# A change to a kernel

A Trainium2 kernel in raw Bass. Each change is traced through the code before it is run; then its result is given, and at the end why.

## The inputs

From the reference program:

~~~python
kernel_name = 'mk_gnn_ffn_d2_gnn_r16_f707b8'
~~~

The reference program's inputs, by name, type and shape:

~~~text
x: float32 [3125, 256]
src: int32 [100000]
dst: int32 [100000]
edge_attr_64: float32 [100000, 64]
L0_gnn_W1: float32 [320, 512]
L0_gnn_b1: float32 [512]
L0_gnn_W2: float32 [512, 256]
L0_gnn_b2: float32 [256]
L0_ffn_gate_w: float32 [256, 16]
L0_ffn_gate_b: float32 [16]
L0_ffn_w1: float32 [16, 256, 512]
L0_ffn_w2: float32 [16, 256, 512]
L0_ffn_w3: float32 [16, 512, 256]
L1_gnn_W: float32 [256, 256]
L1_gnn_b: float32 [256]
L1_ffn_attention_mask: float32 [8, 1, 1, 256]
L1_ffn_wr: float32 [256, 1]
L1_ffn_br: float32 [1]
L1_ffn_w1: float32 [256, 1024]
L1_ffn_b1: float32 [1024]
L1_ffn_w2: float32 [1024, 256]
L1_ffn_b2: float32 [256]
~~~

## The kernel

This version passes the check below. Parts that the changes do not touch are left out, as marked.

~~~python
from contextlib import ExitStack
import concourse.bass as bass
from concourse import mybir
ALU = mybir.AluOpType
ACT = mybir.ActivationFunctionType
AX = mybir.AxisListType
F32 = mybir.dt.float32
BF16 = mybir.dt.bfloat16
F16 = mybir.dt.float16
I32 = mybir.dt.int32
U32 = mybir.dt.uint32
N = 3125
NT = 25
D = 256
# ... lines 15 to 20 left out
SLP = 1920
# ... lines 22 to 24 left out
KR = 126
# ... lines 26 to 32 left out
NX = 16
HID = 512
NS = 64
# ... lines 36 to 43 left out
RG = 4
NAB = 8
AB0 = 2
NEV = 4
OHR = 8
# ... lines 49 to 54 stand in the diff
GROUPS = [list(range(a, min(a + 4, NT))) for a in range(0, NT, 4)]
COMB = [list(range(a, min(a + 2, NT))) for a in range(0, NT, 2)]
# ... lines 57 to 59 left out
NGR = len(GROUPS)
PASSES = [list(range(0, 10)), list(range(10, 19)), list(range(19, 25))]
PAIRS = [[p[i:i + 2] for i in range(0, len(p), 2)] for p in PASSES]
ALL_PAIRS = [pr for p in PAIRS for pr in p]
# ... lines 64 to 71 stand in the diff
        self.arena, self.at = arena, at
    def __call__(self, shape, dt=F32):
# ... lines 74 to 77 left out
        assert self.at + words <= HB, (self.at, words)
        v = self.arena[:, self.at:self.at + words]
        self.at += words
# ... lines 81 to 89 left out
class Lane:
    def __init__(self, e):
        self.e, self.got, self.n, self.at = e, {}, {}, None
    def wait_ge(self, sem, val):
        if val > self.got.get(sem.name, 0):
            self.e.wait_ge(sem, val)
            self.got[sem.name] = val
    def done(self, ins, sem):
        ins.then_inc(sem, 1)
        self.n[sem.name] = self.n.get(sem.name, 0) + 1
        self.at = (sem, self.n[sem.name])
        return self.at
    def hold(self):
        if self.at:
            self.wait_ge(*self.at)
def bc(ap, axis, n):
    v = ap.unsqueeze(axis)
    shape = list(v.shape)
    shape[axis] = n
    return v.broadcast_to(shape)
# ... lines 110 to 123 left out
def program(nc, x, src, dst, attr, gW1, gb1, gW2, gb2, gate_w, gate_b, ew1, ew2, ew3,
            cW, cb, amask, wr, br, fw1, fb1, fw2, fb2, out):
    ctx = ExitStack()
    with ctx:
        def sb(name, shape, dt=F32):
            return ctx.enter_context(nc.sbuf_tensor(name, shape, dt))
# ... lines 130 to 133 left out
        PS = [ctx.enter_context(nc.psum_tensor(f"ps{i}", [128, 512], F32)) for i in range(8)]
        X = sb("X", [128, NT, D])
        XB = sb("XB", [128, NT, D])
        ident = sb("ident", [128, 128])
        iof = sb("iof", [128, 128])
        iop = sb("iop", [128, 1])
        tri = sb("tri", [128, 128])
        ones = sb("ones", [128, 128])
        padc = sb("padc", [128, 1])
# ... lines 143 to 151 left out
        b2g = sb("b2g", [128, D])
        gw = sb("gw", [128, 2, NX])
        gb = sb("gb", [128, NX])
        cWT = sb("cWT", [128, 2, D])
        cbr = sb("cbr", [128, D])
        wrr = sb("wrr", [128, D])
        brr = sb("brr", [128, 1])
        fb1c = sb("fb1c", [128, 8])
        fb2r = sb("fb2r", [128, D])
# ... lines 161 to 167 left out
        top = sb("top", [128, NT, 2])
        tok_in = sb("tok_in", [128, NS], U32)
        epsc = sb("epsc", [128, 1])
        neg1 = sb("neg1", [1, PADS], I32)
        io16 = sb("io16", [128, NX])
        io25 = sb("io25", [128, NT])
        iob25 = sb("iob25", [128, NT], BF16)
# ... lines 175 to 180 stand in the diff
        gf = sb("gf", [128, 1], I32)
        gst = sb("gst", [128, 1])
        cf = sb("cf", [128, 7], I32)
# ... lines 184 to 188 left out
        cidx = sb("cidx", [128, NSB], U32)
# ... lines 190 to 192 left out
        yidx = sb("yidx", [128, KT], U32)
        tab = sb("tab", [128, 8, 15], I32)
# ... lines 195 to 198 left out
        ei = sb("ei", [128, NS], I32)
        newx = sb("newx", [128, NS], I32)
        tok_out = sb("tok_out", [128, NS], U32)
        arena = sb("arena", [128, HB])
        xt_d = nc.dram_tensor("xt_scr", [NT * 128, D], F32).ap()
        y2_d = nc.dram_tensor("y2_scr", [NT * 256, D], F32).ap()
        a_d = nc.dram_tensor("a_scr", [SL * 75 * 128], F16).ap()
        xh_d = nc.dram_tensor("xh_scr", [NT * 128, D], F32).ap()
# ... lines 207 to 211 left out
        ca = Cut(arena)
        azf = ca([512])
# ... lines 214 to 217 left out
        ca = Cut(arena, early + NQ * 65)
# ... lines 219 to 233 left out
        Di = Cut(arena, ca.at)([GE], I32)
        Df = Cut(arena, ca.at + GE)([GE])
# ... lines 236 to 242 left out
        TOP = HB - 3 * SLP
        io16j = Cut(arena, TOP - SLP // 2)([SLP], F16)
        assert ca.at <= TOP - SLP // 2
        ca = Cut(arena, TOP)
        Hg = ca([NSB, 128], I32)
        Dg = ca([NSB, 128], I32)
        Sg = ca([NSB, 128], I32)
        carry = Cut(arena, TOP - SLP // 2)([2, 65])
        cmpc = Cut(arena, TOP)([2, SLP], F16)
        prod = Cut(arena, TOP + SLP)([SLP])
        ub = Cut(arena, TOP + 2 * SLP)([SLP])
        Cf = Dg.bitcast(F32)
        Bf = Sg.bitcast(F32)
        ca = Cut(arena, 10240)
        cWn = ca([2, D])
        weights_at = ca.at
        assert early + NQ * 65 <= weights_at
# ... lines 260 to 291 stand in the diff
        yb = ca([4, D])
        ca2 = Cut(arena, ca.at)
        W3 = Cut(arena, 3072)([NW, 4, D])
        ca = Cut(arena)
        xsb = ca([4, D])
        xT = ca([2, D])
        hs = ca([HID])
        hid = ca([2, HID])
        assert ca.at <= 3072
# ... lines 301 to 307 stand in the diff
        ev3 = ew3.rearrange("e (k p) n -> p (e k) n", p=128)
        ohc = ca2([4 * OHR, 75, 2], BF16)
        ohb = ca2([4 * OHR, 128, 2], BF16)
        ohb_end = ca2.at
# ... lines 312 to 314 left out
        ca = Cut(arena)
# ... lines 316 to 318 left out
        assert HB - NAB * 640 + AB0 * 640 >= ohb_end
        gr = Cut(arena, ca.at)([RG * 2, 512])
        CT2 = ca([2, 2, 256])
        cz = ca([2, D])
        jk = ca([D])
        wsum = ca([NT])
        wm = ca([NT])
        ca = Cut(arena)
        XT3 = ca([2, 2, 512])
        HT3 = ca([8, 512])
        xg = ca([NR, D])
        ohr = ca([8, 128, 4], BF16)
        x3g = ca([NR, D])
        yz = ca([2, D])
# ... lines 333 to 357 left out
        st_dp, st_dc, st_zero, ld_D, ld_DS = (sem(n) for n in ("st_dp", "st_dc", "st_zero", "ld_D", "ld_DS"))
# ... lines 359 to 365 left out
        st_ys = sems("st_ys", 4)
        ld_g = sems("ld_g", RG)
# ... lines 368 to 370 left out
        g_iota = sem("g_iota")
# ... lines 372 to 385 left out
        def sync_program(eng):
# ... lines 387 to 395 left out
            e.wait_ge(g_iota, 1)
# ... lines 397 to 408 left out
            for d_, s_ in ((dc_d, dst), (sc_d, src)):
# ... lines 410 to 412 left out
                e.wait_ge(g_iota, 3)
                eng.dma_start(row(d_[NE:CH * 128]), padt[:, 0:CH * 128 - NE]).then_inc(st_dc, 16)
            e.wait_ge(v_goff, 1)
            for k in range(NQ):
                e.wait_ge(p_seg, k - RA + 1)
# ... lines 418 to 424 stand in the diff
                a, b = g[0], g[-1] + 1
                e.wait_ge(a_xh1, b)
                eng.dma_start(xt_d[a * 128:b * 128, :].rearrange("(t p) d -> p t d", p=128), XB[:, a:b, :]).then_inc(st_xt, 16)
            def expert_weights(i):
                s, m = i % NW, lane_slot(i)
                e.wait_ge(v_once, V_EI)
                e.wait_ge(v_once, V_SLOT)
                e.wait_ge(p_h2, i - NW + 1)
                fresh = eng.value_load(newx[0:1, m:m + 1], min_val=0, max_val=1)
                with eng.If(fresh):
                    r = eng.value_load(ei[0:1, m:m + 1], min_val=0, max_val=NX - 1)
                    eng.dma_start(W1[:, s, :, :], ev1[:, bass.ds(r * 2, 2), :]).then_inc(ld_e1[s], 16)
                    r = eng.value_load(ei[0:1, m:m + 1], min_val=0, max_val=NX - 1)
# ... lines 438 to 444 left out
                with eng.If(fresh):
                    r = eng.value_load(ei[0:1, m:m + 1], min_val=0, max_val=NX - 1)
# ... lines 447 to 473 left out
            for i in range(NS + 1):
                while i < NS and 2 * (m + 1) <= before_slot(i, 0):
                    adjacency_out(m)
                    m += 1
                if i and i - 1 + NW < NS:
                    expert_weights(i - 1 + NW)
                if i == NS - 2:
# ... lines 481 to 484 left out
                m += 1
            def pairs_in(g):
# ... lines 487 to 499 stand in the diff
                    e.wait_ge(st_y[g % NSY], 16 * (g // NSY))
                e.wait_ge(v_yl, b)
                eng.dma_start(y_d[a * 128:b * 128, :].rearrange("(t p) d -> p t d", p=128), yhl[:, a:b, :]).then_inc(st_y[g % NSY], 16)
            for g in range(RG):
                pairs_in(g)
            for g in range(len(COMB)):
                y_out(g)
                if g + RG < len(COMB):
                    pairs_in(g + RG)
# ... lines 509 to 518 left out
        def pool_program(eng):
            e = Lane(eng)
            def iota(ap, pattern, sem_, base=0, cm=0):
                eng.iota(ap, pattern=pattern, base=base, channel_multiplier=cm,
                         allow_small_or_imprecise_dtypes=True).then_inc(sem_, 1)
            eng.memset(neg1[:, :], -1).then_inc(g_iota, 1)
            eng.memset(azf, 0.0).then_inc(g_iota, 1)
            eng.memset(padt[:, :], PADNODE).then_inc(g_iota, 1)
            iota(iof[:, :], [[1, 128]], g_iota)
            iota(iop[:, :], [[0, 1]], g_iota, cm=1)
            iota(ioq, [[1, NQ]], g_iota)
            iota(ioh, [[1, NT]], g_iota)
            iota(ioc[:, :], [[128, 7]], g_iota, cm=1)
            iota(ioj[:, :], [[128, NSB]], g_iota, cm=1)
            iota(io16j, [[1, SLP]], g_iota)
            iota(m42[:, :], [[-3, 42]], g_iota, cm=1)
            iota(io16[:, :], [[1, NX]], g_iota)
            iota(io25[:, :], [[128, NT]], g_iota)
# ... lines 537 to 543 stand in the diff
            e.wait_ge(st_dp, 48)
            eng.indirect_dma_start(Di[0:NQ, :], None, dp_d.rearrange("(g c) -> g c", c=GE),
                                   bass.IndirectOffsetOnAxis(ap=gpi[0:NQ, 0:1], axis=0)).then_inc(ld_D, 16)
            e.wait_ge(v_once, V_IDX)
# ... lines 548 to 553 left out
            def tokens(i):
                m = lane_slot(i)
                e.wait_ge(v_once, V_IDS)
                e.wait_ge(st_xt, 16 * NGR)
                e.wait_ge(p_xT, i - 3)
                eng.indirect_dma_start(xsb[:, i % 4, :], None, xt_d,
                                       bass.IndirectOffsetOnAxis(ap=tok_in[:, m:m + 1], axis=0)).then_inc(ld_xs[i % 4], 16)
            for i in range(4):
                tokens(i)
            for i in range(NS):
                if i + 4 < NS:
                    tokens(i + 4)
                m = lane_slot(i)
# ... lines 567 to 573 stand in the diff
                e.wait_ge(p_k, k - NYV + 1)
                for i in range(NEV):
# ... lines 576 to 578 left out
            def results(g):
# ... lines 580 to 582 left out
                eng.dma_start(x3_d[a * 128:b * 128, :].rearrange("(t p) d -> p t d", p=128), X[:, a:b, :]).then_inc(st_x3, 16)
                f = min(b, NT - 1)
                if a < f:
                    eng.dma_start(out[a * 128:f * 128, :].rearrange("(t p) d -> p t d", p=128), X[:, a:f, :]).then_inc(st_out, 16)
                if b == NT:
                    eng.dma_start(out[(NT - 1) * 128:N, :], X[0:N - (NT - 1) * 128, NT - 1, :]).then_inc(st_out, 16)
            for pr in ALL_PAIRS:
                results(pr)
            def pull(r, into, frm, sem_):
                e.wait_ge(v_once, V_GID)
# ... lines 593 to 601 left out
            for r in range(NR):
                e.wait_ge(v_y, r + 1)
                e.wait_ge(v_once, V_SID)
                e.wait_ge(st_out, 16 * (NP_ + 1))
                eng.indirect_dma_start(
                    out, bass.IndirectOffsetOnAxis(ap=sid[:, r:r + 1], axis=0), x3g[:, r, :], None,
                    bounds_check=N - 1, oob_is_err=False).then_inc(st_fin, 16)
        def scalar_program(eng):
            e = Lane(eng)
            e.wait_ge(ld_cf, 128)
            eng.dma_start(X[:, 0:NT - 1, :], x[0:(NT - 1) * 128, :].rearrange("(t p) d -> p t d", p=128)).then_inc(ld_x, 16)
            e.wait_ge(v_pad, 4)
            eng.dma_start(X[0:N - (NT - 1) * 128, NT - 1, :], x[(NT - 1) * 128:N, :]).then_inc(ld_x, 16)
# ... lines 615 to 618 left out
            eng.dma_start(b2g[:, :], row(gb2).broadcast_to([128, D])).then_inc(ld_w0, 16)
            eng.dma_start(gw[:, :, :], gate_w.rearrange("(k p) n -> p k n", p=128)).then_inc(ld_w0, 16)
            eng.dma_start(gb[:, :], row(gate_b).broadcast_to([128, NX])).then_inc(ld_w0, 16)
            eng.dma_start(cbr[:, :], row(cb).broadcast_to([128, D])).then_inc(ld_w1, 16)
            eng.dma_start(wrr[:, :], wr.rearrange("d o -> o d").broadcast_to([128, D])).then_inc(ld_w1, 16)
            eng.dma_start(brr[:, :], br.rearrange("(a n) -> a n", a=1).broadcast_to([128, 1])).then_inc(ld_w1, 16)
            eng.dma_start(fb1c[:, :], fb1.rearrange("(c p) -> p c", p=128), allow_slow_non_contiguous=True).then_inc(ld_w1, 16)
            eng.dma_start(fb2r[:, :], row(fb2).broadcast_to([128, D])).then_inc(ld_w1, 16)
# ... lines 627 to 632 left out
            e.wait_ge(v_once, V_IDX)
            for m in range(NQ):
# ... lines 635 to 644 left out
                if 44 <= m < 44 + NT:
                    t = m - 44
                    e.wait_ge(v_once, V_NM0)
                    e.wait_ge(a_sum, t + 1)
                    eng.activation(XB[:, t, :], X[:, t, :], ACT.Square, bias=nm[:, t:t + 1],
                                   accum_out=mv[:, t, 1:2]).then_inc(a_sq, 1)
                if m == 44 + NT:
                    e.wait_ge(a_sq, NT)
                    eng.activation(rs[:, :], mv[:, :, 1], ACT.Sqrt, bias=epsc[:, 0:1], scale=1.0 / D).then_inc(a_rs0, 1)
                if 84 <= m < 84 + NT:
                    e.wait_ge(v_once, V_SHIFT0)
# ... lines 656 to 658 left out
            def turned(gi):
                if gi < NGR:
                    n = 128 * len(GROUPS[gi])
# ... lines 662 to 665 left out
            def gate_in(gi, c):
                if 0 <= gi < NGR:
                    n = 128 * len(GROUPS[gi])
                    e.wait_ge(p_gt, 2 * gi + c + 1)
# ... lines 670 to 679 stand in the diff
                    n = 128 * len(GROUPS[gi])
                    for c in range(4):
                        e.wait_ge(p_hid, 4 * gi + c + 1)
                        if gi > 1:
                            e.wait_ge(p_out, GROUPS[gi - 2][-1] + 1)
# ... lines 685 to 688 left out
                if 0 < gi <= NGR:
                    g = GROUPS[gi - 1]
# ... lines 691 to 696 left out
                    for t in g:
                        normalize(t, a_xh1)
# ... lines 699 to 707 stand in the diff
            eng.dma_start(f2, fw2.rearrange("(k p) n -> p k n", p=128)).then_inc(ld_f, 16)
            for h in range(2):
# ... lines 710 to 720 left out
            def adjacency(first, end):
                for h in range(2 * first, 2 * end):
# ... lines 723 to 731 left out
            for i in range(NS):
# ... lines 733 to 739 left out
            e.wait_ge(v_once, V_DEG)
            eng.activation(dinv[:, :], dinv[:, :], ACT.Sqrt).then_inc(a_deg, 1)
            for gi, g in enumerate(COMB):
# ... lines 743 to 745 left out
                e.wait_ge(st_xt, 16 * NGR)
                e.wait_ge(v_nm2, gi + 1)
                for t in g:
                    normalize(t, a_xn)
                    e.wait_ge(a_xn, t + 1)
                    e.wait_ge(p_y, NS)
                    e.wait_ge(p_h2, NS)
# ... lines 753 to 787 left out
        def vector_program(eng):
            e = Lane(eng)
            def own(ins):
                e.done(ins, v_own)
            def stats(t, sem_):
                e.hold()
                own(eng.bn_stats(st6[:, t, :], X[:, t, :]))
                e.hold()
                e.done(eng.bn_aggr(mv[:, t, :], st6[:, t, :]), sem_)
            def shift(a, b, sem_):
                e.hold()
                own(eng.reciprocal(rs[:, a:b], rs[:, a:b]))
# ... lines 800 to 803 left out
            e.done(eng.memset(srci[:, EL:EC], PADNODE), v_pad)
            e.done(eng.memset(X[:, NT - 1, :], 0.0), v_pad)
# ... lines 806 to 814 stand in the diff
            own(eng.memset(gf[0:1, :], 0))
            e.hold()
            own(eng.tensor_scalar(gf[:, :], gf[:, :], 7, None, ALU.logical_shift_right))
            e.hold()
            own(eng.tensor_tensor(gst[:, :], gf[:, :], iop[:, :], ALU.add))
            e.hold()
            e.done(eng.tensor_scalar(cmpg[0:NG, :], ioq[0:NG, :], gst[0:NG, 0:1], None, ALU.is_ge), v_cmp)
# ... lines 822 to 825 left out
            e.done(eng.scalar_tensor_tensor(hp128[0:NQ, :], iop[0:NQ, :], 1.0, gq[0:NQ, :], ALU.mult, ALU.subtract), v_once)
            own(eng.tensor_scalar(tmp, PS[7][:, 0:NQ], -1.0, None, ALU.add))
            e.hold()
            e.done(eng.tensor_scalar(goff, tmp, 128.0, float(LASTROW), ALU.mult, ALU.min), v_goff)
            own(eng.tensor_tensor(hq, ioq, tmp, ALU.subtract))
            e.hold()
            own(eng.tensor_scalar(hp128[0:NQ, :], hp128[0:NQ, :], 128.0, None, ALU.mult))
            own(eng.tensor_tensor(keep[:, 1:NQ], hq[:, 1:NQ], hq[:, 0:NQ - 1], ALU.is_equal))
# ... lines 834 to 908 left out
            for k in range(0, NQ, 2):
# ... lines 910 to 917 left out
                e.done(eng.tensor_tensor(lo[:, s:s + 2, :, 0:64], r1f[:, s:s + 2, :, :], r1b[:, s:s + 2, :, :, 1],
                                         ALU.subtract), v_lo)
                if k == 40:
                    e.wait_ge(a_sum, NT)
                    e.hold()
                    e.done(eng.tensor_scalar(nm[:, :], mv[:, :, 0], -1.0, None, ALU.mult), v_once)
                if k == 80:
                    e.wait_ge(a_rs0, 1)
                    e.hold()
                    own(eng.reciprocal(rs[:, :], rs[:, :]))
                    e.hold()
                    e.done(eng.tensor_tensor(nm[:, :], nm[:, :], rs[:, :], ALU.mult), v_once)
# ... lines 930 to 934 left out
            for g in GROUPS:
# ... lines 936 to 939 left out
                own(eng.tensor_scalar(cn[:, a:b], agg[:, a:b, 64], 1.0, None, ALU.max))
                e.hold()
# ... lines 942 to 965 stand in the diff
                    e.wait_ge(ld_w0, 16 * 7)
                    for t in g:
                        e.wait_ge(a_xh0, t + 1)
                        own(eng.tensor_tensor(X[:, t, :], X[:, t, :], b2g[:, :], ALU.add))
                    for t in g:
                        e.wait_ge(p_out, t + 1)
                        e.hold()
                        e.done(eng.tensor_tensor(X[:, t, :], X[:, t, :], PS[2 + 3 * (t % 2)][:, 0:256], ALU.add), v_x1)
# ... lines 974 to 976 left out
                if 0 <= gi - 2 < NGR:
                    g = GROUPS[gi - 2]
# ... lines 979 to 986 stand in the diff
                    e.hold()
                    own(eng.scalar_tensor_tensor(Cf, Dg, 25.0, Hg, ALU.mult, ALU.add))
# ... lines 989 to 1029 stand in the diff
            e.hold()
            own(eng.tensor_scalar(ei[:, :], io64f[:, :], float(NX - 1), None, ALU.min))
            e.hold()
            own(eng.tensor_tensor(newx[:, 1:NS], ei[:, 1:NS], ei[:, 0:NS - 1], ALU.not_equal))
            e.hold()
# ... lines 1035 to 1078 stand in the diff
                o = 4 * (g % OHR)
                cols = [c[:, 8 * g:8 * g + 8].rearrange("p (g r) -> p g r", r=2) for c in (CB, BB)]
                own(eng.tensor_tensor(ohc[:, o:o + 4, :, :], bc(iob2[:, 0:75, :], 1, 4), bc(cols[0], 2, 75), ALU.is_equal))
                e.done(eng.tensor_tensor(ohb[:, o:o + 4, :, :], bc(iob2[:, :, :], 1, 4), bc(cols[1], 2, 128), ALU.is_equal),
# ... lines 1083 to 1088 left out
            def count_step(c):
                if c < NCS:
                    e.wait_ge(p_deg, c - 3)
                    o = 4 * (c % 4)
                    own(eng.tensor_tensor(ohh[:, o:o + 4, :, :], bc(iob2[:, 0:NT, :], 1, 4),
                                          bc(shi[:, 8 * c:8 * c + 8].rearrange("p (g r) -> p g r", r=2), 2, NT), ALU.is_equal))
                    e.done(eng.tensor_tensor(ohl[:, o:o + 4, :, :], bc(iob2[:, :, :], 1, 4),
# ... lines 1096 to 1101 stand in the diff
                if i < NS:
                    make_until(before_slot(i + 1, 0))
# ... lines 1104 to 1108 left out
                if i:
                    e.wait_ge(p_y, i)
                    if i > 4:
                        e.wait_ge(st_ys[(i - 1) % 4], 16 * ((i - 1) // 4))
                    e.done(eng.tensor_copy(yb[:, (i - 1) % 4, :], PS[6][:, 0:256]), v_yb)
                if i < NS:
# ... lines 1115 to 1117 left out
                if 2 * i == NCS + 2:
# ... lines 1119 to 1121 left out
                    e.done(eng.tensor_tensor(dinv[:, NT - 1:NT], dinv[:, NT - 1:NT], padc[:, :], ALU.add), v_once)
            e.wait_ge(a_deg, 1)
            e.done(eng.reciprocal(dinv[:, :], dinv[:, :]), v_once)
            for gi in range(len(COMB) + 1):
# ... lines 1126 to 1132 stand in the diff
                        for t in g:
                            e.done(eng.scalar_tensor_tensor(X[:, t, :], gr[:, 2 * (gi % RG) + t - a, 256 * j:256 * j + 256],
                                                            top[:, t, j:j + 1], X[:, t, :], ALU.mult, ALU.add), v_c2)
                    e.hold()
                    for t in g:
                        own(eng.bn_stats(st6[:, t, :], X[:, t, :]))
# ... lines 1139 to 1141 left out
                if gi:
                    for t in COMB[gi - 1]:
                        e.wait_ge(a_yh, t + 1)
                        e.done(eng.scalar_tensor_tensor(yhl[:, t, 256:512], XB[:, t, :], YS, yhl[:, t, 0:256],
                                                        ALU.mult, ALU.subtract), v_yl)
                if gi < len(COMB):
                    e.wait_ge(a_rs2, gi + 1)
                    own(eng.reciprocal(rs[:, a:b], rs[:, a:b]))
# ... lines 1150 to 1153 left out
            def conv_pair(q):
# ... lines 1155 to 1165 left out
                for t in pr:
# ... lines 1167 to 1170 left out
                    e.done(eng.tensor_tensor(X[:, t, :], X[:, t, :], XB[:, t, :], ALU.add), v_res)
            q = 0
            for n in range(len(PASSES)):
# ... lines 1174 to 1179 left out
                for i, t in enumerate(PASSES[n]):
# ... lines 1181 to 1191 left out
            own(eng.tensor_scalar(jk[:, 0:1], padc[:, :], -1.0, 1.0, ALU.mult, ALU.add))
            own(eng.tensor_scalar(jk[:, 1:2], padc[:, :], -3.0e38, None, ALU.mult))
            def pads_last(ap):
# ... lines 1195 to 1201 stand in the diff
            e.done(eng.tensor_scalar(vv, wm, 0.0, 0.0, ALU.is_ge, ALU.add, accum_out=cnt3[:, 0:1]), v_cnt3)
            e.wait_ge(p_tot, 1)
            own(eng.tensor_scalar(one[:, 2:3], PS[5][:, 0:1], float(KEEP), None, ALU.is_lt))
            e.hold()
            own(eng.tensor_scalar(one[:, 0:1], one[:, 2:3], -2.0, 1.0, ALU.mult, ALU.add))
            own(eng.tensor_scalar(one[:, 1:2], one[:, 2:3], float(N - 2 * KEEP + 1), float(KEEP), ALU.mult, ALU.add))
# ... lines 1208 to 1212 left out
            for r, sh in enumerate(SHIFTS):
# ... lines 1214 to 1217 left out
                own(eng.tensor_tensor(cmp3[:, 0:n, :], bc(vv, 1, n), bc(cand.bitcast(F32)[:, 0:n], 2, NT), ALU.is_ge))
                e.hold()
                e.done(eng.tensor_reduce(cnt3[:, 0:n], cmp3[:, 0:n, :], AX.X, ALU.add), v_cnt3)
                e.wait_ge(p_tot, r + 2)
                own(eng.tensor_scalar(hit[:, 0:n], PS[5][:, 0:n], one[:, 1:2], 0.0, ALU.is_ge, ALU.add,
# ... lines 1223 to 1291 left out
        def tensor_program(eng):
            e = Lane(eng)
            e.wait_ge(v_cmp, 1)
            e.wait_ge(v_once, V_CST)
            eng.matmul(PS[6][0:NQ, 0:1], cmpg[0:NG, :], ones[0:NG, 0:1], start=True, stop=True)
            eng.matmul(PS[7][:, 0:NQ], ones[0:NG, :], cmpg[0:NG, :], start=True, stop=True).then_inc(p_once, 1)
# ... lines 1298 to 1303 left out
            e.wait_ge(v_once, V_DF)
# ... lines 1305 to 1314 left out
            e.wait_ge(v_once, V_IDX)
# ... lines 1316 to 1342 left out
            def gate_in(gi, c):
                if 0 <= gi < NGR:
                    e.wait_ge(a_xh1, GROUPS[gi][-1] + 1)
# ... lines 1346 to 1349 left out
            for gi in range(NGR + 2):
                if gi < NGR:
                    n, s = 128 * len(GROUPS[gi]), gi % 2
                    for c in range(4):
                        z = PS[3 + c % 2]
                        e.wait_ge(a_ht, 4 * gi + c - 1)
                        e.wait_ge(a_xt, GROUPS[gi][-1] + 1)
# ... lines 1357 to 1364 left out
                if 0 < gi <= NGR:
                    g, s = GROUPS[gi - 1], (gi - 1) % 2
                    for j, t in enumerate(g):
# ... lines 1368 to 1377 left out
                if gi > NGR:
                    gate_in(gi - 2, 0)
                    gate_in(gi - 2, 1)
                if 0 <= gi - 2 < NGR:
                    g = GROUPS[gi - 2]
                    e.wait_ge(v_lg, gi - 2)
                    for j, t in enumerate(g):
                        for c in range(2):
                            e.wait_ge(a_xt1, 2 * (gi - 2) + c + 1)
                            ins = eng.matmul(PS[6][:, NX * j:NX * j + NX], XT1[:, c, j * 128:(j + 1) * 128], gw[:, c, :],
# ... lines 1388 to 1396 stand in the diff
            e.wait_ge(v_x1, NT)
            for h in range(2):
# ... lines 1399 to 1404 left out
            e.wait_ge(a_ct, NGR)
            for a in range(2):
                for b in range(2):
# ... lines 1408 to 1419 stand in the diff
                e.wait_ge(a_xT, i)
                e.wait_ge(a_cols, 8)
                eng.transpose(PS[4][:, 0:128], xsb[:, i % 4, 0:128], ident[:, :])
                eng.transpose(PS[4][:, 128:256], xsb[:, i % 4, 128:256], ident[:, :]).then_inc(p_xT, 1)
            def adjacency(first, end):
                for g in range(first, end):
                    e.wait_ge(a_cw, 1)
                    e.wait_ge(v_onehot, g + 1)
                    for x_ in range(2):
                        h = 2 * g + x_
                        e.wait_ge(a_adj, h - 2)
                        for r in range(4 * x_, 4 * x_ + 4):
# ... lines 1432 to 1504 left out
            e.wait_ge(v_yb, NS)
            for n, tiles in enumerate(PASSES):
                for k in range(KT):
# ... lines 1508 to 1510 left out
                    for i, t in enumerate(tiles):
# ... lines 1512 to 1518 left out
                        lhs = ab[0:KR, (o + AB0) % NAB, i * 128:(i + 1) * 128]
# ... lines 1520 to 1530 left out
            def total(r):
# ... lines 1532 to 1534 left out
                eng.matmul(PS[5][:, 0:n], ones[:, :], cnt3[:, 0:n], start=True, stop=True).then_inc(p_tot, 1)
            for r in range(9):
                total(r)
            e.wait_ge(v_once, V_TWO)
            eng.matmul(PS[5][:, 0:2 * NT], tri[:, :], two, start=True, stop=True)
            eng.matmul(PS[6][:, 0:2 * NT], ones[:, :], two, start=True, stop=True).then_inc(p_once, 1)
            e.wait_ge(v_once, V_RID)
# ... lines 1542 to 1556 left out
            for gi, g in enumerate(GROUPS3):
# ... lines 1558 to 1567 left out
                for j, r in enumerate(g):
                    z = PS[(5, 6, 2, 7)[r % 4]][:, 0:256]
                    e.wait_ge(v_y, r - 3)
                    e.wait_ge(v_once, V_SID)
# ... lines 1572 to 1601 left out
~~~

## The check

Each version is built for the chip and then run in the instruction-level simulator with its race detector on. The run must end, and the outputs must be finite and agree with the reference within bounds. A version can fail by a data race, a semaphore race, a deadlock, NaN or inf, wrong values, a read of memory that it has not written, or a refusal by the build. The simulator fills memory that was never written with NaN and refuses most reads of bytes that still belong to an earlier tile.

## Change 1, to the kernel above

~~~diff
--- before.py
+++ after.py
@@ -49,6 +49,7 @@
 ABANK = (5, 7, 1)
 XT_AT = 86
 NCS = EC // 8
+OHS = ((0, 9), (9, 18), (18, NT))
 G0 = 4
 HB = 28600
 SHIFTS = (27, 23, 19, 15, 11, 7, 3, 0)
@@ -64,8 +65,8 @@
 NP_ = len(ALL_PAIRS)
 TBANK = [7] * 10 + [7, 0, 1]
 OBANK = [3] * 5 + [6] * 5 + [6, 2, 7]
-(V_CST, V_STA, V_DF, V_IDX, V_NM0, V_SHIFT0, V_COLS, V_M, V_EI, V_SLOT, V_IDS, V_DEG, V_DINV, V_TWO, V_RID, V_GID,
- V_SID) = range(1, 18)
+(V_CST, V_STA, V_DF, V_IDX, V_NM0, V_SHIFT0, V_COLS, V_M, V_SLOT, V_SLOT1, V_SLOT2, V_EI, V_IDS, V_DEG, V_DINV, V_TWO, V_RID,
+ V_GID, V_SID) = range(1, 20)
 P_STA, P_UB, P_POS, P_CW, P_IDS, P_TWO, P_RID = range(1, 8)
 class Cut:
     def __init__(self, arena, at=0):
@@ -175,6 +176,11 @@
         iob4 = sb("iob4", [128, 128, 4], BF16)
         iob2 = sb("iob2", [128, 128, 2], BF16)
         io64 = sb("io64", [128, NS])
+        iop1 = sb("iop1", [128, 1])
+        iotk = sb("iotk", [128, NT, 2], BF16)
+        notfirst = sb("notfirst", [128, NX, NT], BF16)
+        upto = sb("upto", [128, 128], BF16)
+        onesb = sb("onesb", [128, 128], BF16)
         io64f = sb("io64f", [128, NS])
         ones16 = sb("ones16", [128, 128], F16)
         padt = sb("padt", [1, 128], I32)
@@ -260,32 +266,28 @@
         CT = ca([2, 512])
         XT1 = ca([2, 512])
         lg = ca([NT, NX])
-        ex = ca([NT, NX])
+        ex = ca([NT, 2])
         mx = ca([NT, 8])
         mi = ca([NT, 8], U32)
-        sm = ca([NT])
         HT = ca([2, 4, 512])
         mlp_end = ca.at
         ca = Cut(arena, mlp_end)
         sm2 = ca([NT])
-        idf = ca([NT, 2])
-        M = ca([NT * 2, NX])
-        pos = ca([NT * 2, NX])
-        tot = ca([NT * 2, NX])
-        inc = ca([NX, NT * 2])
-        one50 = ca([NT * 2])
-        til = ca([NX, NT])
-        nt = ca([NX])
+        idb = ca([NT, 2], BF16)
+        M = ca([NX, NT, 2], BF16)
+        inc = ca([NX, NT])
+        place = ca([NX, NT, 2])
+        full = ca([NX], I32)
         end = ca([NX])
         base = ca([NX])
         slot = ca([NT * 2])
         cmp = ca([NS, NX])
         iv = ca([2, NT * 2], I32)
         sv = ca([2, NT, 2], BF16)
-        two_p = ca([NT, 2], BF16)
-        idv = idf.rearrange("p t k -> p (t k)")
-        Mf = M.rearrange("p a e -> p (a e)")
-        posf, totf = pos.rearrange("p a e -> p (a e)"), tot.rearrange("p a e -> p (a e)")
+        Mk = M.rearrange("p e t k -> p (e t) k")
+        incf = inc.rearrange("p e t -> p (e t)")
+        notf = notfirst.rearrange("p e t -> p (e t)")
+        assert ca.at <= TOP
         ca = Cut(arena, weights_at)
         W1 = ca([NW, 2, HID])
         W2 = ca([NW, 2, HID])
@@ -301,7 +303,7 @@
         ohs = Cut(arena, 3072)([NT, 128, 2], BF16)
         mov = Cut(arena, 3072 + NT * 128)([NT * 2, 64, 2], BF16)
         ca3 = Cut(arena, 3072 + NT * 256)
-        ids1, ids2, ids3 = ca3([NS]), ca3([NS]), ca3([NS], U32)
+        ids1, ids2, ids3 = ca3([NS]), ca3([NS]), ca3([NS])
         assert ca3.at <= 10240
         ev1 = ew1.rearrange("e (k p) n -> p (e k) n", p=128)
         ev2 = ew2.rearrange("e (k p) n -> p (e k) n", p=128)
@@ -418,7 +420,8 @@
                 r = eng.value_load(goff[0:1, k:k + 1], min_val=0, max_val=LASTROW)
                 eng.dma_start(ring[:, k % RA, :], attr_v[bass.ds(r, 128), :]).then_inc(ld_ring[k % RA], 16)
                 if k == 40:
-                    eng.dma_start(y2_d[2 * N:NT * 256, :].rearrange("(p r) d -> p (r d)", r=2), azf[0:NT * 128 - N, :]).then_inc(st_zero, 16)
+                    for j in range(2):
+                        eng.dma_start(y2_d[j * NT * 128 + N:(j + 1) * NT * 128, :], azf[0:NT * 128 - N, 0:D]).then_inc(st_zero, 16)
             e.wait_ge(v_agg, NGR)
             eng.dma_start(cWn, cW.rearrange("(k p) n -> p k n", p=128)).then_inc(ld_cw, 16)
             for g in GROUPS:
@@ -487,13 +490,15 @@
                 a, b = COMB[g][0], COMB[g][-1] + 1
                 for i in range(4):
                     e.wait_ge(st_ys[i], 16 * (NS // 4))
-                e.wait_ge(st_zero, 16)
+                e.wait_ge(st_zero, 32)
                 e.wait_ge(p_y, NS)
                 e.wait_ge(p_adj, SL // 4)
                 if g >= RG:
                     e.wait_ge(v_c2, 2 * (COMB[g - RG][-1] + 1))
-                eng.dma_start(gr[:, 2 * (g % RG):2 * (g % RG) + b - a, :],
-                              y2_d[a * 256:b * 256, :].rearrange("(t p r) d -> p t (r d)", p=128, r=2)).then_inc(ld_g[g % RG], 16)
+                for j in range(2):
+                    eng.dma_start(gr[:, 2 * (g % RG):2 * (g % RG) + b - a, j * D:(j + 1) * D],
+                                  y2_d[(j * NT + a) * 128:(j * NT + b) * 128, :].rearrange("(t p) d -> p t d", p=128)
+                                  ).then_inc(ld_g[g % RG], 16)
             def y_out(g):
                 a, b = COMB[g][0], COMB[g][-1] + 1
                 if g >= NSY:
@@ -537,7 +542,12 @@
             iota(iob25[:, :], [[1, NT]], g_iota)
             iota(iob4[:, :, :], [[1, 128], [0, 4]], g_iota)
             iota(iob2[:, :, :], [[1, 128], [0, 2]], g_iota)
-            iota(io64[:, :], [[1, NS]], g_iota)
+            iota(io64[:, :], [[128, NS]], g_iota)
+            iota(iop1[:, :], [[0, 1]], g_iota, base=1, cm=1)
+            iota(iotk[:, :, :], [[1, NT], [NT, 2]], g_iota)
+            eng.memset(notfirst[:, :, :], 1.0).then_inc(g_iota, 1)
+            e.wait_ge(g_iota, 20)
+            eng.memset(notfirst[:, :, 0:1], 0.0).then_inc(g_iota, 1)
             iota(tab[:, 7, :], [[1, 15]], g_iota, base=1)
             iota(late[:, :], [[128, NR]], g_iota, cm=1)
             e.wait_ge(v_once, V_STA)
@@ -567,7 +577,7 @@
                 e.wait_ge(v_yb, i + 1)
                 eng.indirect_dma_start(
                     y2_d, bass.IndirectOffsetOnAxis(ap=tok_out[:, m:m + 1], axis=0), yb[:, i % 4, :], None,
-                    bounds_check=2 * N - 1, oob_is_err=False).then_inc(st_ys[i % 4], 16)
+                    bounds_check=NT * 256 - 1, oob_is_err=False).then_inc(st_ys[i % 4], 16)
             for k in range(KT):
                 for g in range((y_rows(k) - 1) // 256 + 1):
                     e.wait_ge(st_y[g % NSY], 16 * (g // NSY + 1))
@@ -670,10 +680,6 @@
                     if gi:
                         e.wait_ge(p_gm, GROUPS[gi][0])
                     eng.activation(XT1[:, c, 0:n], PS[c][:, 0:n], ACT.Identity).then_inc(a_xt1, 1)
-            def top_exp(gi):
-                a, b = GROUPS[gi][0], GROUPS[gi][-1] + 1
-                e.wait_ge(v_ex, gi + 1)
-                eng.activation(ex[:, a:b, :], ex[:, a:b, :], ACT.Exp).then_inc(a_exp, 1)
             turned(0)
             for gi in range(NGR + 2):
                 if gi < NGR:
@@ -699,9 +705,8 @@
                 if gi > NGR:
                     gate_in(gi - 2, 0)
                     gate_in(gi - 2, 1)
-                if gi > 2:
-                    top_exp(gi - 3)
-            top_exp(NGR - 1)
+            e.wait_ge(v_ex, 1)
+            eng.activation(ex, ex, ACT.Exp).then_inc(a_exp, 1)
             e.wait_ge(p_out, NT)
             e.wait_ge(p_hid, 4 * NGR)
             eng.dma_start(f1, fw1.rearrange("(k p) n -> p k n", p=128)).then_inc(ld_f, 16)
@@ -806,9 +811,11 @@
             own(eng.memset(ones16[:, :], 1.0))
             own(eng.memset(ones[:, :], 1.0))
             own(eng.memset(epsc[:, :], LNEPS))
-            e.wait_ge(g_iota, 17)
+            e.wait_ge(g_iota, 21)
             own(eng.tensor_scalar(ident[:, :], iof[:, :], iop[:, 0:1], None, ALU.is_equal))
             own(eng.tensor_scalar(tri[:, :], iof[:, :], iop[:, 0:1], None, ALU.is_gt))
+            own(eng.memset(onesb[:, :], 1.0))
+            own(eng.tensor_scalar(upto[:, :], iof[:, :], iop[:, 0:1], -1.0, ALU.is_le, ALU.mult))
             e.done(eng.tensor_scalar(padc[:, :], iop[:, :], float(N - (NT - 1) * 128), None, ALU.is_ge), v_once)
             e.wait_ge(ld_gf, 32)
             e.hold()
@@ -942,24 +949,6 @@
                 own(eng.reciprocal(cn[:, a:b], cn[:, a:b]))
                 e.hold()
                 e.done(eng.tensor_tensor(agg[:, a:b, 0:64], agg[:, a:b, 0:64], bc(cn[:, a:b], 2, 64), ALU.mult), v_agg)
-            def two_best(gi):
-                a, b = GROUPS[gi][0], GROUPS[gi][-1] + 1
-                e.hold()
-                own(eng.tensor_reduce(sm[:, a:b], lg[:, a:b, :], AX.X, ALU.max))
-                e.hold()
-                e.done(eng.tensor_tensor(ex[:, a:b, :], lg[:, a:b, :], bc(sm[:, a:b], 2, NX), ALU.subtract), v_ex)
-                e.wait_ge(a_exp, gi + 1)
-                own(eng.tensor_reduce(sm[:, a:b], ex[:, a:b, :], AX.X, ALU.add))
-                e.hold()
-                own(eng.reciprocal(sm[:, a:b], sm[:, a:b]))
-                e.hold()
-                own(eng.tensor_tensor(ex[:, a:b, :], ex[:, a:b, :], bc(sm[:, a:b], 2, NX), ALU.mult))
-                e.hold()
-                for t in range(a, b):
-                    own(eng.max(mx[:, t, :], ex[:, t, :]))
-                e.hold()
-                for t in range(a, b):
-                    own(eng.max_index(mi[:, t, :], mx[:, t, :], ex[:, t, :]))
             for gi in range(NGR + 2):
                 if 0 < gi <= NGR:
                     g = GROUPS[gi - 1]
@@ -979,8 +968,12 @@
                     e.wait_ge(p_gm, g[-1] + 1)
                     e.done(eng.tensor_tensor(lg[:, g[0]:g[-1] + 1, :], PS[6][:, 0:NX * len(g)].rearrange("p (t x) -> p t x", x=NX),
                                              bc(gb[:, :], 1, len(g)), ALU.add), v_lg)
-                if gi > 2:
-                    two_best(gi - 3)
+                    e.hold()
+                    for t in g:
+                        own(eng.max(mx[:, t, :], lg[:, t, :]))
+                    e.hold()
+                    for t in g:
+                        own(eng.max_index(mi[:, t, :], mx[:, t, :], lg[:, t, :]))
                 if gi == 3:
                     e.wait_ge(ld_DS, 16 * 2 * NSB)
                     own(eng.tensor_scalar(Hg, Sg, 7, None, ALU.logical_shift_right))
@@ -989,41 +982,50 @@
                     own(eng.scalar_tensor_tensor(Bf, Hg, -128.0, Sg, ALU.mult, ALU.add))
                     e.hold()
                     e.done(eng.tensor_tensor(Cf, Cf, bc(n75[:, :], 2, 128), ALU.add), v_once)
-            two_best(NGR - 1)
-            e.hold()
-            own(eng.tensor_tensor(sm2, mx[:, :, 0], mx[:, :, 1], ALU.add))
-            e.hold()
-            own(eng.reciprocal(sm2, sm2))
-            e.hold()
-            own(eng.tensor_tensor(top[:, :, :], mx[:, :, 0:2], bc(sm2, 2, 2), ALU.mult))
-            own(eng.tensor_copy(idf, mi[:, :, 0:2]))
-            e.hold()
-            own(eng.scalar_tensor_tensor(idf[:, NT - 1, :], bc(padc[:, 0], 1, 2), 100.0, idf[:, NT - 1, :], ALU.mult, ALU.add))
-            e.hold()
-            e.done(eng.tensor_tensor(M, bc(io16[:, :], 1, NT * 2), bc(idv, 2, NX), ALU.is_equal), v_once)
-            own(eng.tensor_scalar(two_p[:, :, 0], iof[:, 0:NT], 0.0, iop[:, 0:1], ALU.mult, ALU.add))
-            e.hold()
-            own(eng.tensor_scalar(two_p[:, :, 1], two_p[:, :, 0], 2.0, 2.0, ALU.mult, ALU.add))
-            e.hold()
-            own(eng.tensor_scalar(two_p[:, :, 0], two_p[:, :, 1], -1.0, None, ALU.add))
+            e.hold()
+            own(eng.tensor_copy(idb, mi[:, :, 0:2]))
+            e.hold()
+            own(eng.scalar_tensor_tensor(idb[:, NT - 1, :], bc(padc[:, 0], 1, 2), 100.0, idb[:, NT - 1, :], ALU.mult, ALU.add))
+            e.hold()
+            e.done(eng.tensor_tensor(M, bc(iob2[:, 0:NX, :], 2, NT), bc(idb, 1, NX), ALU.is_equal), v_once)
+            e.done(eng.tensor_tensor(ex, mx[:, :, 0:2], bc(mx[:, :, 0], 2, 2), ALU.subtract), v_ex)
             e.wait_ge(p_once, P_POS)
-            for b in range(2):
-                own(eng.tensor_copy(posf[:, 400 * b:400 * b + 400], PS[b][:, 0:400]))
-                own(eng.tensor_copy(totf[:, 400 * b:400 * b + 400], PS[2 + b][:, 0:400]))
-            own(eng.memset(one50, 1.0))
-            e.hold()
-            for x_ in range(NX):
-                own(eng.tensor_tensor_scan(inc[:, x_, :], one50, tot[:, :, x_], 0.0, ALU.mult, ALU.add))
-            e.hold()
-            own(eng.tensor_tensor(til, bc(inc[:, :, NT * 2 - 1], 2, NT), bc(io25[:, :], 1, NX), ALU.is_gt))
-            e.hold()
-            own(eng.tensor_reduce(nt, til, AX.X, ALU.add))
-            e.hold()
-            own(eng.tensor_tensor_scan(end, one50[:, 0:NX], nt, 0.0, ALU.mult, ALU.add))
-            e.hold()
-            own(eng.tensor_tensor(base, end, nt, ALU.subtract))
-            e.hold()
-            own(eng.tensor_scalar(base, base, 128.0, None, ALU.mult))
+            own(eng.tensor_tensor_scan(incf, notf, PS[1][:, 0:NX * NT], 0.0, ALU.mult, ALU.add))
+            e.hold()
+            own(eng.tensor_scalar(full, inc[:, :, NT - 1], 127.0, None, ALU.add))
+            e.hold()
+            own(eng.tensor_scalar(full, full, -128, None, ALU.bitwise_and))
+            own(eng.tensor_tensor(incf, incf, PS[0][:, 0:NX * NT], ALU.add))
+            e.hold()
+            own(eng.tensor_tensor_scan(end, ones[:, 0:NX], full, 0.0, ALU.mult, ALU.add))
+            e.hold()
+            own(eng.tensor_tensor(base, end, full, ALU.subtract))
+            e.hold()
+            own(eng.tensor_tensor(inc, inc, bc(base, 2, NT), ALU.add))
+            e.hold()
+            own(eng.tensor_tensor(place, M, bc(inc, 3, 2), ALU.mult))
+            e.hold()
+            own(eng.tensor_reduce(slot, place.rearrange("p e t k -> p (t k) e"), AX.X, ALU.add))
+            e.hold()
+            own(eng.scalar_tensor_tensor(slot[:, NT * 2 - 2:NT * 2], bc(padc[:, 0], 1, 2), 100000.0,
+                                         slot[:, NT * 2 - 2:NT * 2], ALU.mult, ALU.add))
+            e.hold()
+            own(eng.tensor_copy(iv[:, 0, :], slot))
+            e.hold()
+            own(eng.tensor_scalar(iv[:, 1, :], iv[:, 0, :], 7, None, ALU.logical_shift_right))
+            e.hold()
+            own(eng.tensor_scalar(iv[:, 0, :], iv[:, 0, :], 127, None, ALU.bitwise_and))
+            e.hold()
+            own(eng.tensor_copy(sv.rearrange("p c t k -> p c (t k)"), iv))
+            e.hold()
+            own(eng.tensor_tensor(mov[:, NT:2 * NT, :, :], bc(iob2[:, 0:64, :], 1, NT), bc(sv[:, 1, :, :], 2, 64), ALU.is_equal))
+            e.hold()
+            own(eng.tensor_scalar(mov[:, 0:NT, :, :], mov[:, NT:2 * NT, :, :], iop1[:, 0:1], None, ALU.mult))
+            e.hold()
+            own(eng.tensor_tensor(mov[:, NT:2 * NT, :, :], mov[:, NT:2 * NT, :, :], bc(iotk[:, :, :], 2, 64), ALU.mult))
+            for a, b in OHS:
+                e.done(eng.tensor_tensor(ohs[:, a:b, :, :], bc(iob2[:, :, :], 1, b - a), bc(sv[:, 0, a:b, :], 2, 128), ALU.is_equal),
+                       v_once)
             own(eng.tensor_tensor(cmp, bc(io64[:, :], 2, NX), bc(end, 1, NS), ALU.is_ge))
             e.hold()
             own(eng.tensor_reduce(io64f[:, :], cmp, AX.X, ALU.add))
@@ -1035,44 +1037,19 @@
             for m in LANE0[0:2]:
                 own(eng.memset(newx[:, m:m + 1], 1))
             e.done(eng.memset(newx[:, LANE0[2]:LANE0[2] + 1], 1), v_once)
-            e.hold()
-            own(eng.tensor_tensor(pos, pos, inc.rearrange("p e a -> p a e"), ALU.add))
-            e.hold()
-            own(eng.tensor_tensor(pos, pos, tot, ALU.subtract))
-            e.hold()
-            own(eng.tensor_tensor(pos, pos, bc(base, 1, NT * 2), ALU.add))
-            e.hold()
-            own(eng.tensor_tensor(pos, pos, M, ALU.mult))
-            e.hold()
-            own(eng.tensor_reduce(slot, pos, AX.X, ALU.add))
-            e.hold()
-            own(eng.scalar_tensor_tensor(slot[:, NT * 2 - 2:NT * 2], bc(padc[:, 0], 1, 2), 100000.0,
-                                         slot[:, NT * 2 - 2:NT * 2], ALU.mult, ALU.add))
-            e.hold()
-            own(eng.tensor_copy(iv[:, 0, :], slot))
-            e.hold()
-            own(eng.tensor_scalar(iv[:, 1, :], iv[:, 0, :], 7, None, ALU.logical_shift_right))
-            e.hold()
-            own(eng.tensor_scalar(iv[:, 0, :], iv[:, 0, :], 127, None, ALU.bitwise_and))
-            e.hold()
-            own(eng.tensor_copy(sv.rearrange("p c t k -> p c (t k)"), iv))
-            e.hold()
-            own(eng.tensor_tensor(mov[:, NT:2 * NT, :, :], bc(iob2[:, 0:64, :], 1, NT), bc(sv[:, 1, :, :], 2, 64), ALU.is_equal))
-            own(eng.tensor_tensor(ohs[:, :, :, :], bc(iob2[:, :, :], 1, NT), bc(sv[:, 0, :, :], 2, 128), ALU.is_equal))
-            e.hold()
-            own(eng.tensor_tensor(mov[:, 0:NT, :, :], mov[:, NT:2 * NT, :, :], bc(two_p, 2, 64), ALU.mult))
-            e.hold()
-            e.done(eng.tensor_tensor(mov[:, NT:2 * NT, :, :], mov[:, NT:2 * NT, :, :], bc(iob2[:, 0:NT, :], 2, 64), ALU.mult), v_once)
             e.wait_ge(p_once, P_IDS)
-            own(eng.tensor_copy(ids1, PS[0][:, 0:64]))
-            e.hold()
-            own(eng.scalar_tensor_tensor(ids1, PS[0][:, 64:128], 256.0, ids1, ALU.mult, ALU.add))
-            e.hold()
-            own(eng.tensor_scalar(ids3, ids1, -1.0, 0.0, ALU.add, ALU.max))
+            own(eng.tensor_copy(ids1, PS[2][:, 0:64]))
+            e.hold()
+            own(eng.scalar_tensor_tensor(ids1, PS[2][:, 64:128], 128.0, ids1, ALU.mult, ALU.add))
+            e.hold()
+            own(eng.tensor_scalar(ids2, ids1, float(NT * 128 + 1), float(NT * 128), ALU.is_ge, ALU.mult))
+            e.hold()
+            own(eng.tensor_tensor(ids3, ids1, ids2, ALU.subtract))
+            e.hold()
+            e.done(eng.tensor_scalar(tok_in[:, :], ids3, -1.0, 0.0, ALU.add, ALU.max), v_once)
             own(eng.tensor_scalar(ids2, ids1, 0.0, 100000.0, ALU.is_equal, ALU.mult))
             e.hold()
-            own(eng.tensor_scalar(tok_in[:, :], ids3, 1, None, ALU.logical_shift_right))
-            e.done(eng.scalar_tensor_tensor(tok_out[:, :], ids1, -1.0, ids2, ALU.add, ALU.add), v_once)
+            own(eng.scalar_tensor_tensor(tok_out[:, :], ids1, -1.0, ids2, ALU.add, ALU.add))
             def onehots(g):
                 e.wait_ge(a_cols, 8)
                 e.wait_ge(p_adj, 2 * (g - OHR + 1))
@@ -1096,6 +1073,12 @@
                                              bc(slo[:, 8 * c:8 * c + 8].rearrange("p (g r) -> p g r", r=2), 2, 128),
                                              ALU.is_equal), v_ohl)
             make_until(OHR)
+            e.wait_ge(a_exp, 1)
+            own(eng.tensor_tensor(sm2, ex[:, :, 0], ex[:, :, 1], ALU.add))
+            e.hold()
+            own(eng.reciprocal(sm2, sm2))
+            e.hold()
+            own(eng.tensor_tensor(top[:, :, :], ex, bc(sm2, 2, 2), ALU.mult))
             for c in range(4):
                 count_step(c)
             for i in range(NS + 1):
@@ -1126,7 +1109,7 @@
                 if gi < len(COMB):
                     g = COMB[gi]
                     a, b = g[0], g[-1] + 1
-                    e.wait_ge(ld_g[gi % RG], 16 * (gi // RG + 1))
+                    e.wait_ge(ld_g[gi % RG], 32 * (gi // RG + 1))
                     for j in range(2):
                         if j:
                             e.wait_ge(v_c2, 2 * a + len(g))
@@ -1195,7 +1178,7 @@
                 e.hold()
                 own(eng.scalar_tensor_tensor(ap[:, NT - 1:NT], ap[:, NT - 1:NT], jk[:, 0:1], jk[:, 1:2], ALU.mult, ALU.add))
             pads_last(wm)
-            e.wait_ge(g_iota, 19)
+            e.wait_ge(g_iota, 23)
             for r in range(7):
                 own(eng.tensor_scalar(tab[:, r, :], tab[:, 7, :], SHIFTS[r], None, ALU.logical_shift_left))
             e.hold()
@@ -1388,9 +1371,9 @@
                                              start=(c == 0), stop=(c == 1))
                         ins.then_inc(p_gm, 1)
             e.wait_ge(v_once, V_M)
-            for (b, lhs) in ((0, tri), (2, ones)):
-                eng.matmul(PS[b][:, 0:400], lhs[:, :], Mf[:, 0:400], start=True, stop=True)
-                ins = eng.matmul(PS[b + 1][:, 0:400], lhs[:, :], Mf[:, 400:800], start=True, stop=True)
+            for b, lhs in ((1, onesb), (0, upto)):
+                for k in range(2):
+                    ins = eng.matmul(PS[b][:, 0:NX * NT], lhs[:, :], Mk[:, :, k], start=(k == 0), stop=(k == 1))
             ins.then_inc(p_once, 1)
             e.wait_ge(v_once, V_COLS)
             e.wait_ge(a_ht, 4 * NGR)
@@ -1408,12 +1391,13 @@
                     ins = eng.transpose(PS[7][:, b * 256 + a * 128:b * 256 + a * 128 + 128],
                                         cWn[:, a, b * 128:(b + 1) * 128], ident[:, :])
             ins.then_inc(p_once, 1)
-            e.wait_ge(v_once, V_SLOT)
-            for t in range(NT):
-                for j in range(2):
-                    ins = eng.matmul(PS[0][:, 0:128].rearrange("p (c m) -> p c m", c=2), ohs[:, t, :, j],
-                                     mov.rearrange("p (c t) m j -> p t c m j", c=2)[:, t, :, :, j],
-                                     start=(t == 0 and j == 0), stop=(t == NT - 1 and j == 1))
+            for q, (a, b) in enumerate(OHS):
+                e.wait_ge(v_once, (V_SLOT, V_SLOT1, V_SLOT2)[q])
+                for t in range(a, b):
+                    for j in range(2):
+                        ins = eng.matmul(PS[2][:, 0:128].rearrange("p (c m) -> p c m", c=2), ohs[:, t, :, j],
+                                         mov.rearrange("p (c t) m j -> p t c m j", c=2)[:, t, :, :, j],
+                                         start=(t == 0 and j == 0), stop=(t == NT - 1 and j == 1))
             ins.then_inc(p_once, 1)
             def tokens_turned(i):
                 e.wait_ge(ld_xs[i % 4], 16 * (i // 4 + 1))
~~~

### Trace

1. Hunks in order.
 - Constants: `OHS` is added. `v_once` targets are renumbered: V_M=8, V_SLOT=9, V_SLOT1=10, V_SLOT2=11, V_EI=12, V_IDS=13, V_DEG=14.
 - SBUF: iop1, iotk, notfirst, upto and onesb are added.
 - Arena: `ex` shrinks to [NT,2], `sm` goes, and idb/M/inc/place/full replace idf/pos/tot; ids3 becomes F32.
 - Sync: two zeroing DMAs, st_zero 32, two loads per `pairs_in`.
 - Pool: io64 steps by 128, four more g_iota increments, wider bounds_check.
 - Scalar: one Exp on `ex` replaces the per-group `top_exp`.
 - Vector: `two_best` goes, max works on `lg`, slot arithmetic is rewritten, and `top` is computed after `make_until(OHR)`.
 - PE: bf16 rank matmuls into PS[1] and PS[0]; id matmuls into PS[2] in three chunks.

2. Does `g_iota` 21 cover the new constants? Three memsets, then iof, iop, ioq, ioh, ioc, ioj, io16j, m42, io16, io25 make 13. With iob25, iob4, iob2 and io64 it is 17, the old target. iop1 is 18, iotk 19 and the first notfirst memset 20. The pool waits for 20, and the second memset makes 21. tab and late reach 23, the new later wait. The counts agree.

3. Do the `v_once` numbers match the code order? The Cf add is V_COLS and M is V_M. The three ohs writes give 9, 10, 11. The last newx memset gives 12 = V_EI, and tok_in 13 = V_IDS. padc's dinv add is 14. All match. tok_out is now written after V_IDS, but its reader waits `v_yb, i + 1`. Between the two writes the vector lane holds on v_own counts that include tok_out, so that reader is ordered.

4. Is the rank right? Bank 1 holds each tile's count per expert. The scan multiplies by notf, which is 0 at t=0, so it restarts per expert and gives inclusive counts. `upto` is -1 where column m <= partition k, so bank 0 is minus the count at partitions >= m. Their sum is the exclusive position. `full` is (count+127) & -128; for 130 it is 256, and `base` is the sum of the earlier ones. Slot id = iop1 + 128*(t + 25k), so id 3201 is choice 1 of token 0. ids2 subtracts 3200, then 1, giving token 0. tok_out is 3200, and `pairs_in` with j=1, a=0 reads from row 3200. This is consistent. Factors 128 and 49 are exact in bf16.

5. Are the new operands legal? Each vector instruction reads at most one PSUM operand (PS[1] in the scan, PS[0] in the add), which is the limit the Trainium skill states. The rank matmuls give 400 fp32 columns, inside one 2 KiB bank, started by k=0 and accumulated by k=1 with nothing between them in that bank. Whether left-out PE lines use PS[2] between P_POS and the id chunks is not shown.

6. The y2 padding: rows 3125..3199 and 6325..6399 are zeroed, 75 rows each from azf[0:75, 0:256]. Two DMAs give 32, which `st_zero, 32` requires. Scatter rows are k*3200 + token with token < 3125, disjoint from them. Loads add 2*16 per group, and the vector waits `32 * (gi // RG + 1)`: 32 at gi=0, 64 at gi=4. Slot reuse is gated by v_c2. Nothing is wrong here.

7. Exp: the vector writes `ex` with v_ex; scalar waits 1, applies Exp and increments a_exp. The vector waits `a_exp, 1` before reading. That pair is ordered. `max` now runs on lg after a hold, and the padding ids are pushed past 15. `top` is read only after the expert loop. The removed waits go with their producers.

8. Where does `ex` lie, now that its last read has moved late? `ca = Cut(arena, 10240)` and cWn takes 512 words, so weights_at = 10752. CT is 10752..11776, XT1 11776..12800, lg 12800..13200, ex 13200..13250, mx 13250..13450, mi ..13650, HT ..17746, sm2 17746..17771.

9. What else uses words 13200..13250? `ca = Cut(arena, weights_at)` is followed by W1 = [NW,2,HID], NW*1024 words from 10752, then W2 of the same size. NW's line is left out. With NW=2, W2 slot 0 is 12800..13824 and holds ex. With NW of 3 to 7, W1 slot 2 is 12800..13824 and holds ex. The three lanes forced fresh by the newx memsets suggest NW=3.

10. What gates those loads? `expert_weights(i)` waits `v_once, V_EI`, then V_SLOT (9, already passed), then `p_h2, i - NW + 1`, which is 0 or less for i < NW. For i=2, NW=3 that is 0. Then value_load of newx; the entries in LANE0 are set to 1, so the load is taken. `eng.dma_start(W1[:, s, :, :], ...)` writes 12800..13824. In the loop, `expert_weights(i - 1 + NW)` starts at i = 1, so the first NW calls come before it, in lines left out.

11. Do earlier releases protect ex? Before the change `two_best` consumed `ex` before M, so V_EI and V_SLOT both followed every read. Now the vector order is: V_M, v_ex, the slot work, V_EI (12), ids and V_IDS (13), tok_out, `make_until(OHR)`, then `e.wait_ge(a_exp, 1)` and the reads of ex into sm2 and top. So `ex` is read after both V_EI and V_IDS have been signalled.

12. Could a left-out wait in `expert_weights` save it? A W3 wait on P_IDS or V_IDS would guard ohs, which lies at 3072 onward under W3. It could delay W1 for i=2 through issue order on sync. Yet both precede the vector's reads, with `make_until(OHR)` in between: one-hots waiting `a_cols, 8`, with writes of 4*75*2 and 4*128*2 elements each. No printed increment follows the `top` instruction before the sync loads. Nothing printed orders the DMA after the reads of `ex`.

13. Consequence: the DMA may land on `ex` before or while the vector reads ex[:, :, 0] and ex[:, :, 1]. If it lands first, `top` would come from expert weights. Scalar's Exp writing `ex` is also unordered with the load on the printed lines. With the race detector on, the unordered DMA write against the vector read is reported before any output is compared.

14. Is sm2 also at risk? For NW=3, yb is 16896..17920 and covers 17746; yb is written by the same vector lane later, and only behind its wait on `p_y`. The ex overlap is the single finding.

15. Weighing: the routing arithmetic, semaphore counts and bank use close on the printed lines. The deferred normalisation leaves `ex` live in memory that V_EI hands to the expert weights. The forecast is a data race between the sync weight DMA and the vector's late reads of `ex`; wrong routing weights would come only behind it. The remaining doubt is an unseen gate in the left-out sync lines.

Verdict before the run: it fails with a data race (chance of passing: 8 in 100).

### Result

The version failed with a data race.

~~~text
RaceCondition: Single-core race (core 0)
WRITE(arena) without proper synchronization with prior op READ(arena) which is DVE instruction #533, but this WRITE is only synchronized with DVE instructions through #509. The current op is SDMA packets on HWDGE queue of SP (qSPDynamicHW) engines 0,1,2,3,4,5,6,7,8,9,10,11,12,13,14,15 (#159 on engine 0).
Prior Instruction I-12683 : DVE TensorTensor wait:S[a_exp]>=1 out=[dt.float32@arena_set+17746:[[28600, 128], [1, 25]]] in=[dt.float32@arena_set+13200:[[28600, 128], [2, 25]], dt.float32@arena_set+13201:[[28600, 128], [2, 25]]] op=AluOpType.add  update:S[v_own]++1
Current Instruction I-2101 :  SP DMACopy out=[dt.float32@arena_set+12800:[[28600, 128], [512, 2], [1, 512]], R64[SP_bcreg0_lo:SP_bcreg0_hi]] in=[dt.float32@in_L0_ffn_w1_dram_set:R[SP_tmp_2099][[512, 128], [65536, 2], [1, 512]], R64[SP_bcreg0_lo:SP_bcreg0_hi]] queue=qSPDynamicHW mode=Copy oob_is_err=True cce_op=AluOpType.bypass single_packet=False ant_dge_precooked=True  update:S[ld_e1_2]+=16
~~~

## Trying a fix

Step 11 found it: the message's prior READ, DVE #533, is the add into `sm2` (17746) from `ex` (13200, 13201). The WRITE is SP's `W1` slot 2 load at 12800, ordered only through #509. `ex` needs storage outside the arena; the persistent `top` has its exact shape.

~~~diff
--- before.py
+++ after.py
@@ -267,5 +267,5 @@
         XT1 = ca([2, 512])
         lg = ca([NT, NX])
-        ex = ca([NT, 2])
+        ex = top[:, :, :]
         mx = ca([NT, 8])
         mi = ca([NT, 8], U32)
~~~

The difference, Exp and normalisation now run in `top`, which no weight load touches; `v_ex` and `a_exp` still order them, and the last multiply is elementwise in place. No count changes. Later arena tiles move down 50 words; `sm2` becomes 17696..17721, still above the three-slot W2's end at 16896. The remaining risk is a second fault behind the first, perhaps a left-out use of bank 2 or of the id scratch after V_IDS. Chance of passing: 80 in 100.

The patched version passed the check.

The run confirms that moving the two values into `top` clears the race and that the 50-word shift does no harm in the simulator; the patched version was not run on a chip. It cures the fault and adds no wait. The late normalisation stays. Leaving the arena is one way and not a need: words that no buffer released before the last read covers would also do, as would a signal after the last read of `ex` that the loads wait for. The forecast's doubts about bank 2 and the id scratch rested on left-out lines, and no fault showed there.

## Why change 1 failed

Memory that two buffers share may be refilled only after the last read of the old one: `expert_weights` waits for V_EI and for no later vector signal that is printed, so every read of `ex` in the arena had to precede that signal. `two_best` ran before M, hence before V_EI, and protected the overlap. A chip is exposed too: the Trainium skill's overview calls unsynchronised concurrent access to the same memory a real hazard. Routing weights could be wrong.

The trace in hindsight. The trace's forecast was right. Steps 8, 10 and 11 decided it: where `ex` lies, what gates the loads, and reads after V_EI. Step 9 inferred NW=3 from `LANE0`. The slot number in the message asks for at least 3. The assert on `ohb_end` points the same way: 3 gives 24416 against a limit of 24760, and 4 gives 26464, if the left-out `Cut` lines pack two BF16 elements to a word. Step 14's clearing of `sm2` rests on that value, and the patched version, which keeps `sm2` in the arena, passed. Step 12's doubt about an unseen gate is settled for this load. Whether step 13's Exp against the load is a second unordered pair rests on left-out lines, and the message does not name it. Step 5's doubt about PS[2] did not show in the passing run.

To carry over. When a change delays the last read of a buffer carved from a shared arena, compute which later buffers cover its words, and check that the semaphore releasing them is signalled after that new last read.
